# A change to a kernel

A Trainium2 kernel in Tile. Each change is traced through the code before it is run; then its result is given, and at the end why.

## The inputs

From the reference program:

~~~python
kernel_name = 'mk_perceiver_d1_seqx_r2_31ae89'
~~~

The reference program's inputs, by name, type and shape:

~~~text
x: float32 [16, 128, 512]
ctx_1024: float32 [16, 2048, 512]
L0_attn_Wq_down: float32 [512, 1024]
L0_attn_Wk_down: float32 [512, 1024]
L0_attn_Wv_down: float32 [512, 1024]
L0_attn_Wq_up_c: float32 [64, 16]
L0_attn_Wq_up_e: float32 [64, 16]
L0_attn_Wk_up_c: float32 [64, 16]
L0_attn_Wk_up_e: float32 [64, 16]
L0_attn_Wv_up: float32 [64, 32]
L0_attn_Wc: float32 [512, 512]
L0_ffn_Wr: float32 [8, 512]
L0_ffn_A: float32 [8, 64, 512]
L0_ffn_Bw: float32 [8, 512, 64]
~~~

## The kernel

This version passes the check below.

~~~python
import math
from contextlib import ExitStack
import numpy as np
import concourse.bass as bass
import concourse.tile as tile
from concourse import bacc, mybir
from concourse._compat import with_exitstack
from concourse.bass_utils import run_bass_kernel_spmd
F32 = mybir.dt.float32
I32 = mybir.dt.int32
U32 = mybir.dt.uint32
AF = mybir.ActivationFunctionType
ALU = mybir.AluOpType
AX = mybir.AxisListType
PSUM = bass.MemoryType.PSUM
P = 128
B, S, V, D = 16, 128, 2048, 512
H, L, DH = 16, 64, 32
DE = DH // 2
Q = P // 32
E, R = 8, 64
KC = D // P
VC = V // 512
HC = H // 4
TOP = 2
EPS = 1e-5
SCALE = 1.0 / math.sqrt(DH)
NEG = -1e30
C_ID, C_MASK, C_COS, C_SIN = 0, 128, 256, 384
C_ONE, C_TWO, C_ONER, C_TWOR, C_RANK, C_P = 514, 515, 516, 517, 518, 519
C_N = 520
PARTNERS = [i ^ 1 for i in range(DH)]
def constants():
    c = np.zeros((P, C_N), np.float32)
    c[:, C_ID : C_ID + P] = np.eye(P)
    c[:, C_MASK : C_MASK + P] = np.where(np.tril(np.ones((S, S), bool)), 0.0, NEG)
    inv = (1.0 / np.float32(10000.0) ** (np.arange(0, DE, 2, dtype=np.float32) / DE)).astype(np.float32)
    freqs = np.arange(S, dtype=np.float32)[:, None] * inv[None, :]
    emb = np.concatenate((freqs, freqs), axis=-1)
    cos, sin = np.ones((DH, S), np.float32), np.zeros((DH, S), np.float32)
    cos[DE:] = np.cos(emb).T
    sin[DE:] = np.sin(emb).T * np.tile(np.array([-1.0, 1.0], np.float32), DE // 2)[:, None]
    c[:, C_COS : C_COS + S] = np.tile(cos, (4, 1))
    c[:, C_SIN : C_SIN + S] = np.tile(sin, (4, 1))
    at = np.arange(P)
    c[:, C_ONE], c[:, C_TWO] = at < R, at >= R
    c[:, C_ONER], c[:, C_TWOR] = R * (at < R), R * (at >= R)
    c[:, C_RANK], c[:, C_P] = at % R, at
    return c
@with_exitstack
def perceiver_block(ctx: ExitStack, tc: tile.TileContext, io: dict, out: bass.AP):
    nc = tc.nc
    const = ctx.enter_context(tc.tile_pool(name="const", bufs=1))
    p1 = ctx.enter_context(tc.tile_pool(name="p1", bufs=1))
    p2 = ctx.enter_context(tc.tile_pool(name="p2", bufs=2))
    p3 = ctx.enter_context(tc.tile_pool(name="p3", bufs=3))
    p4 = ctx.enter_context(tc.tile_pool(name="p4", bufs=4))
    ps_sc = ctx.enter_context(tc.tile_pool(name="ps_sc", bufs=2, space=PSUM))
    ps_av = ctx.enter_context(tc.tile_pool(name="ps_av", bufs=2, space=PSUM))
    ps_acc = ctx.enter_context(tc.tile_pool(name="ps_acc", bufs=4, space=PSUM))
    dram = ctx.enter_context(tc.tile_pool(name="dram", bufs=2, space=bass.MemoryType.DRAM))
    cst = const.tile([P, C_N], F32, name="cst")
    nc.scalar.dma_start(cst[:, : C_MASK], io["consts"][:, : C_MASK])
    nc.gpsimd.dma_start(cst[:, C_MASK :], io["consts"][:, C_MASK :])
    ident = cst[:, C_ID : C_ID + P]
    ones = const.tile([P, P], F32, name="ones")
    nc.gpsimd.memset(ones, 1.0)
    mhalf = const.tile([P, 1], F32, name="mhalf")
    nc.gpsimd.memset(mhalf, -0.5)
    pT = const.tile([P, Q, H, 32], F32, name="pT")
    nc.gpsimd.memset(pT, 0.0)
    class InOrder:
        def __init__(self, engine):
            self.engine = engine
        def __getattr__(self, name):
            issue = getattr(self.engine, name)
            return lambda *args, **kwargs: tc.keep_in_program_order(issue(*args, **kwargs))
    pe, dve, act, pool, sp = map(InOrder, (nc.tensor, nc.vector, nc.scalar, nc.gpsimd, nc.sync))
    matmul, transpose, load = pe.matmul, pe.transpose, sp.dma_start
    def bank(of, tag, name):
        return of.tile([P, 512], F32, tag=tag, name=name)
    def column(at):
        return cst[:, at : at + 1]
    def early(b):
        return b < 2
    def late(b):
        return b >= B - 2
    class Norm:
        def __init__(self, src, name, n=P, tag="h", mixed=False, hT=None, by_act=False):
            self.src, self.name, self.n, self.tag, self.mixed, self.hT = src, name, n, tag, mixed, hT
            self.by_act = by_act
        def moments(self, later=False):
            n = self.n
            stats = p2.tile([P, 6], F32, tag="stats", name=f"st_{self.name}")[:n]
            dve.bn_stats(stats, self.src)
            self.mv = p2.tile([P, 2], F32, tag="mv", name=f"mv_{self.name}")[:n]
            dve.bn_aggr(self.mv, stats)
            return self if later else self.root()
        def root(self):
            n = self.n
            self.rstd = p2.tile([P, 1], F32, tag="rstd", name=f"rs_{self.name}")[:n]
            pool.tensor_scalar_add(self.rstd, self.mv[:, 1:2], EPS)
            pool.tensor_tensor(self.rstd, self.rstd, mhalf[:n], ALU.pow)
            if self.by_act:
                self.shift = p2.tile([P, 1], F32, tag="shift", name=f"sh_{self.name}")
                pool.tensor_scalar(
                    self.shift, self.mv[:, 0:1], self.rstd, -1.0, ALU.mult, ALU.mult
                )
            return self
        def rows(self):
            of = p2 if self.tag == "h" else p1
            self.h = of.tile([P, D], F32, tag=self.tag, name=f"{self.tag}_{self.name}")[: self.n]
            to, of = self.h, self.src
            if self.by_act:
                act.activation(to, of, AF.Identity, bias=self.shift, scale=self.rstd)
                return self
            if self.mixed:
                to = to.rearrange("p (c a j) -> p c a j", c=KC, j=Q)
                of = of.rearrange("p (c j a) -> p c a j", c=KC, j=Q)
            dve.tensor_scalar(to, of, self.mv[:, 0:1], self.rstd, ALU.subtract, ALU.mult)
            return self
        def turned(self):
            of, tag = self.hT
            self.hT = of.tile([P, Q, KC, 32], F32, tag=tag, name=f"{tag}_{self.name}")
            if self.mixed:
                tr = bank(ps_acc, "acc", f"tr_{self.name}")
                for c in range(KC):
                    transpose(tr[:, c * P : (c + 1) * P], self.h[:, c * P : (c + 1) * P], ident)
                act.copy(
                    self.hT.rearrange("p i c b -> p c i b"),
                    tr.rearrange("p (c i b) -> p c i b", c=KC, i=Q),
                )
                return self.hT
            t = p2.tile([P, Q, KC, 32], F32, tag="turn", name=f"turn_{self.name}")
            dve.transpose(
                t.rearrange("p j c b -> p c j b"),
                self.h.rearrange("p (c j a) -> p c j a", c=KC, j=Q),
            )
            d = dram.tile([P, Q, P], F32, tag="turn", name=f"d_{self.name}")
            sp.dma_start(d, t.rearrange("p j c b -> p j (c b)"))
            sp.dma_start(
                self.hT.rearrange("p i c b -> p i (c b)"),
                d.rearrange("(i a) j f -> (a j) i f", i=Q),
            )
            return self.hT
    w, down = {}, {}
    up = const.tile([P, 3, DH], F32, name="up")
    def load_weight(n, tag="ctxT"):
        down[n] = []
        for g in range(2):
            t = p4.tile([P, 4, D], F32, tag=tag, name=f"down_{n}_{g}")
            load(
                t, io[f"W{n}_downT"][g * 512 : (g + 1) * 512].rearrange("(a p) c -> p a c", p=P)
            )
            down[n].append(t)
    def fold_products(i, n, g):
        banks = [bank(ps_acc, "acc", f"fold_{n}_{g}_{j}") for j in range(2)]
        for a in range(4):
            for j, ps in enumerate(banks):
                rows = slice(j * L, (j + 1) * L)
                matmul(
                    ps[a * DH : (a + 1) * DH, :], up[rows, i, :], down[n][g][rows, a, :],
                    start=True, stop=True,
                )
        folded = []
        for j, ps in enumerate(banks):
            t = p2.tile([P, D], F32, tag=("h", "turn")[j], name=f"folded_{n}_{g}_{j}")
            (dve.tensor_copy if j else act.copy)(t, ps)
            folded.append(t)
        return folded
    def fold_turned(n, g, folded):
        if n not in w:
            w[n] = const.tile([P, KC, D], F32, name=f"w_{n}")
        by_head = w[n].rearrange("p c (g a j e) -> p c g a j e", g=2, a=4, j=2)
        for j, t in enumerate(folded):
            tr = bank(ps_sc, "sc", f"tr_fold_{n}_{g}_{j}")
            for c in range(KC):
                transpose(tr[:, c * P : (c + 1) * P], t[:, c * P : (c + 1) * P], ident)
            (dve.tensor_copy if j else act.copy)(
                by_head[:, :, g, :, j, :], tr.rearrange("p (c a e) -> p c a e", c=KC, a=4)
            )
    xs, turned_cts, cts = {}, {}, {}
    def load_x(b):
        if b < B:
            xs[b] = p3.tile([P, D], F32, tag="x", name=f"x_{b}")
            load(xs[b], io["x"][b])
    def load_turned(b, v):
        if b < B:
            t = p4.tile([P, KC, 512], F32, tag="ctxT", name=f"ctxT_{b}_{v}")
            load(t, io["ctxT"][b, v])
            turned_cts[b, v] = t
    def load_ctx(b, v):
        if b < B:
            t = p4.tile([P, 4, D], F32, tag="ctx", name=f"ctx_{b}_{v}")
            load(
                t, io["ctx"][b, v * 512 : (v + 1) * 512].rearrange("(p j) d -> p j d", j=4)
            )
            cts[b, v] = t
    norms, hTs = {}, {}
    mores, halves_of, state = {}, {}, {}
    scs, mxs, psc, parts, dens, rdens, avs, spreads, trs = ({} for _ in range(9))
    x1s, x2s, projected, partners, turned_qk, values, hTvs = ({} for _ in range(7))
    atts, ys, yTs, os_, routes, mids, ffns = ({} for _ in range(7))
    def norm1(b):
        norms[1, b] = Norm(xs[b], f"1_{b}", mixed=early(b), hT=(p2, "hT1"), by_act=b > 2).moments()
    def turn(n, b):
        hTs[n, b] = norms[n, b].turned()
    def score(b, v, js=range(4)):
        ct, hT = turned_cts[b, v], hTs[1, b]
        if 0 in js:
            psc[b, v] = bank(ps_sc, "sc", f"psc_{b}_{v}").rearrange("p (j t) -> p j t", j=4)
        ps = psc[b, v]
        for j in js:
            for c in range(KC):
                matmul(
                    ps[:, j, :], ct[:, c, j * P : (j + 1) * P], hT[:, :, c, :],
                    start=(c == 0), stop=(c == KC - 1),
                )
    def keep_score(b, v):
        if v == 0:
            scs[b] = p1.tile([P, VC, 4, S], F32, tag="blocks" if b == 1 else "sc", name=f"sc_{b}")
            mxs[b] = p1.tile([P, 4, S], F32, tag="mx", name=f"mx_{b}")
        sc, mx, ps = scs[b], mxs[b], psc.pop((b, v))
        act.copy(sc[:, v], ps)
        if 0 < v < VC - 1:
            dve.tensor_tensor(mx, ps, mx if v > 1 else sc[:, 0], ALU.max)
        if v == VC - 1:
            most = p1.tile([P, S], F32, tag="most", name=f"most_{b}")
            for to, in0, in1 in (
                (mx[:, 2:], ps[:, 2:], mx[:, 2:]), (ps[:, :2], ps[:, :2], mx[:, :2]),
                (mx[:, 3], ps[:, 1], mx[:, 3]), (ps[:, 0], ps[:, 0], mx[:, 2]), (most, ps[:, 0], mx[:, 3]),
            ):
                dve.tensor_tensor(to, in0, in1, ALU.max)
            mxs[b] = most
    def scored(b, v):
        score(b, v)
        keep_score(b, v)
    def turn_max(b):
        trs[b] = bank(ps_acc, "acc", f"tr_m_{b}")
        transpose(trs[b][:, :S], mxs.pop(b), ident)
    def most(b):
        nm = p2.tile([P, 1], F32, tag="nm", name=f"nm_{b}")
        dve.tensor_reduce(nm, trs.pop(b)[:, :S], AX.X, ALU.max, negate=True)
        trs[b] = nm
    def spread(b):
        spreads[b] = bank(ps_acc, "acc", f"spread_{b}")
        transpose(spreads[b][:, :S], trs.pop(b).to_broadcast([P, P]), ident)
    def less(b, v):
        sc = scs[b]
        dve.tensor_tensor(
            sc[:, v], sc[:, v], spreads[b][:, None, :S].to_broadcast([P, 4, S]), ALU.add
        )
    def power(b, v):
        act.activation(scs[b][:, v], scs[b][:, v], AF.Exp)
    def sums(b, by=dve):
        sc = scs[b]
        part = p1.tile([P, S], F32, tag="part", name=f"part_{b}")
        parts[b] = part
        if by_halves(b):
            of = halves_of[b]
            dve.tensor_reduce(
                part.rearrange("p (m t) -> p m t", m=2),
                of[:, :2].rearrange("p m v k t -> p m t (v k)"), AX.X, ALU.add,
            )
            return
        t = p1.tile([P, 4, S], F32, tag="first", name=f"sums_{b}")
        for v in range(1, VC):
            by.tensor_tensor(t, sc[:, v], t if v > 1 else sc[:, 0], ALU.add)
        by.tensor_tensor(t[:, :2], t[:, :2], t[:, 2:], ALU.add)
        by.tensor_tensor(part, t[:, 0], t[:, 1], ALU.add)
    HT, HD = S // 2, D // 2
    def by_halves(b):
        return 1 < b < B - 1
    def context_halves(b, v, by=pool):
        if not by_halves(b):
            return
        ct = cts[b, v]
        b11, b12, b21, b22 = (ct[:, 2 * k : 2 * k + 2, n * HD : (n + 1) * HD] for k in (0, 1) for n in (0, 1))
        more = p4.tile([P, 3, 2, HD], F32, tag="more", name=f"more_{b}_{v}")
        by.tensor_tensor(more[:, 1], b22, b12, ALU.subtract)
        by.tensor_tensor(b12, b12, b11, ALU.subtract)
        by.tensor_tensor(more[:, 0], b22, b12, ALU.subtract)
        by.tensor_tensor(more[:, 2], b21, more[:, 0], ALU.subtract)
        mores[b, v] = more
    def token_halves(b):
        sc = scs[b]
        a11, a12, a21, a22 = (
            sc[:, :, 2 * k : 2 * k + 2, m * HT : (m + 1) * HT] for m in (0, 1) for k in (0, 1)
        )
        t = p1.tile([P, 4, VC, 2, HT], F32, tag="blocks", name=f"blocks_{b}")
        pool.tensor_tensor(t[:, 0], a11, a12, ALU.add)
        dve.tensor_tensor(t[:, 1], a21, a22, ALU.add)
        dve.tensor_tensor(a21, a11, a21, ALU.subtract)
        dve.tensor_tensor(t[:, 2], t[:, 1], a11, ALU.subtract)
        pool.tensor_tensor(t[:, 3], t[:, 0], t[:, 1], ALU.subtract)
        halves_of[b] = t
    def attend_halves(b, v, parts=(0, 1)):
        sc, ct, more, t = scs[b], cts[b, v], mores[b, v], halves_of.get(b)
        if (v, parts[0]) == (0, 0):
            avs[b] = [bank(ps_av, "av", f"av_{b}_{i}") for i in range(2)]
        one, two = avs[b]
        low, high = slice(0, HT), slice(HT, S)
        left, right = slice(0, HD), slice(HD, D)
        of_k = []
        if 0 in parts:
            of_k = [(
                (low, left, one, sc[:, v, k, low], ct[:, k, left]),
                (high, left, two, sc[:, v, 2 + k, high], more[:, 2, k]),
            ) for k in range(2)]
        if 1 in parts:
            of_k += [(
                (low, left, two, sc[:, v, 2 + k, low], ct[:, 2 + k, left]),
                (high, left, one, t[:, 2, v, k], more[:, 0, k]),
                (low, right, two, t[:, 3, v, k], ct[:, 2 + k, right]),
                (high, right, two, t[:, 1, v, k], ct[:, k, right]),
            ) for k in range(2)]
        for k, products in enumerate(of_k):
            for at, cols, ps, tokens, features in products:
                matmul(
                    ps[at, cols], tokens, features,
                    start=(v == 0 and k % 2 == 0 and cols == left),
                    stop=(v == VC - 1 and k % 2 == 1 and cols == right),
                )
        if 1 in parts:
            for k, at in enumerate((low, high)):
                matmul(
                    one[at, right], sc[:, v, k, high], more[:, 1, k], start=False, stop=(v == VC - 1)
                )
    def attended(b):
        if not by_halves(b):
            return
        one, _ = avs[b]
        first = p1.tile([P, 2, HD], F32, tag="first", name=f"first_{b}")
        moved = p1.tile([P, 2, HD], F32, tag="moved", name=f"moved_{b}")
        act.copy(moved[HT:], one[:HT].rearrange("p (n d) -> p n d", n=2))
        act.copy(first[:HT, 0], one[:HT, :HD])
        state[b] = first, moved
    def halves_of_product(b):
        return (ps.rearrange("p (n d) -> p n d", n=2) for ps in avs[b])
    def begin_join(b):
        if not by_halves(b):
            return
        (one, two), (first, moved) = halves_of_product(b), state[b]
        dve.tensor_tensor(moved[HT:], one[HT:], moved[HT:], ALU.add)
        dve.tensor_tensor(two[HT:], two[HT:], moved[HT:, :1].to_broadcast([HT, 2, HD]), ALU.add)
        act.copy(first[:HT, 1], two[HT:, 1])
    def joined(b):
        if not by_halves(b):
            return
        (one, two), (first, moved) = halves_of_product(b), state.pop(b)
        dve.tensor_tensor(two[HT:], two[HT:], moved[HT:, 1:].to_broadcast([HT, 2, HD]), ALU.add)
        dve.tensor_tensor(two[:HT], two[:HT], first[:HT], ALU.add)
    def attend(b, v, parts=(0, 1)):
        if by_halves(b):
            return attend_halves(b, v, parts)
        if parts == (0,):
            return
        sc, ct = scs[b], cts[b, v]
        if v == 0:
            avs[b] = bank(ps_av, "av", f"av_{b}")
        for j in range(4):
            matmul(
                avs[b], sc[:, v, j, :], ct[:, j, :],
                start=(v == 0 and j == 0), stop=(v == VC - 1 and j == 3),
            )
    def whole(b):
        dens[b] = bank(ps_acc, "acc", f"den_{b}")
        transpose(dens[b][:, :P], parts.pop(b), ident)
    def portion(b):
        rdens[b] = p2.tile([P, 1], F32, tag="rden", name=f"rden_{b}")
        dve.tensor_reduce(rdens[b], dens.pop(b)[:, :P], AX.X, ALU.add)
        dve.reciprocal(rdens[b], rdens[b])
    def x1_of(b):
        of = avs.pop(b)
        if by_halves(b):
            of = of[1]
        x1s[b] = p2.tile([P, D], F32, tag="x1", name=f"x1_{b}")
        dve.scalar_tensor_tensor(x1s[b], of, rdens.pop(b), xs.pop(b), ALU.mult, ALU.add)
        norms[2, b] = Norm(x1s[b], f"2_{b}", mixed=b in (0, B - 1), hT=(p1, "hT2"), by_act=0 < b < B - 1).moments()
    def project(b, n, ms=range(HC)):
        hT = hTs[2, b]
        if 0 in ms:
            projected[n, b] = bank(ps_acc, "acc", f"{n}_{b}")
        ps = projected[n, b]
        for m in ms:
            for c in range(KC):
                matmul(
                    ps[:, m * P : (m + 1) * P], w[n][:, c, m * P : (m + 1) * P], hT[:, :, c, :],
                    start=(c == 0), stop=(c == KC - 1),
                )
    def rotate(b, n, by=pool):
        ps = projected.pop((n, b))
        partner = p1.tile([P, HC, S], F32, tag=f"{n}P", name=f"{n}P_{b}")
        dve.stream_shuffle(partner.rearrange("p c t -> p (c t)"), ps, PARTNERS)
        ps = ps.rearrange("p (c t) -> p c t", c=HC)
        dve.tensor_tensor(
            ps, ps, cst[:, None, C_COS : C_COS + S].to_broadcast([P, HC, S]), ALU.mult
        )
        by.tensor_tensor(
            partner, partner, cst[:, None, C_SIN : C_SIN + S].to_broadcast([P, HC, S]), ALU.mult
        )
        partners[n, b] = ps, partner
    def rotated(b, n):
        ps, partner = partners.pop((n, b))
        turned_qk[n, b] = p1.tile([P, HC, S], F32, tag=f"{n}T", name=f"{n}T_{b}")
        dve.tensor_tensor(turned_qk[n, b], ps, partner, ALU.add)
    def order_tokens(b, copy=pool.tensor_copy):
        hTvs[b] = p1.tile([P, KC, S], F32, tag="hTv", name=f"hTv_{b}")
        copy(
            hTvs[b].rearrange("p c (i b) -> p c i b", i=Q),
            hTs[2, b].rearrange("p i c b -> p c i b"),
        )
    def project_v(b):
        hT = hTvs.pop(b)
        ps = bank(ps_acc, "acc", f"v_{b}")
        for c in range(KC):
            matmul(ps, hT[:, c, :], w["v"][:, c, :], start=(c == 0), stop=(c == KC - 1))
        projected["v", b] = ps
    def keep_v(b):
        values[b] = p1.tile([P, D], F32, tag="vv", name=f"vv_{b}")
        act.copy(values[b], projected.pop(("v", b)))
    def compare(b):
        qT, kT = turned_qk.pop(("q", b)), turned_qk.pop(("k", b))
        pss = [
            bank(*((ps_sc, "sc") if j < 2 else (ps_acc, "acc")), f"pss_{b}_{j}") for j in range(4)
        ]
        for c in range(HC):
            for j, ps in enumerate(pss):
                of = slice(j * DH, (j + 1) * DH)
                matmul(
                    ps[:, c * S : (c + 1) * S], qT[of, c, :], kT[of, c, :], start=True, stop=True
                )
        atts[b] = (
            p1.tile([P, H, S], F32, tag="att", name=f"att_{b}"),
            p2.tile([P, H], F32, tag="nmx", name=f"nmx_{b}"),
            p2.tile([P, H], F32, tag="sm", name=f"sm_{b}"),
            p2.tile([P, H], F32, tag="rsm", name=f"rsm_{b}"),
            pss,
        )
    def powers(b, g):
        att, nmx, sm, rsm, pss = atts[b]
        hs = slice(4 * g, 4 * g + 4)
        dve.scalar_tensor_tensor(
            att[:, hs, :],
            pss[g].rearrange("p (h t) -> p h t", h=4), SCALE,
            cst[:, None, C_MASK : C_MASK + S].to_broadcast([P, 4, S]),
            ALU.mult, ALU.add,
        )
        dve.tensor_reduce(nmx[:, hs], att[:, hs, :], AX.X, ALU.max, negate=True)
        for i in range(hs.start, hs.stop):
            act.activation(
                att[:, i, :], att[:, i, :], AF.Exp,
                bias=nmx[:, i : i + 1], accum_out=sm[:, i : i + 1],
            )
    def divided(b, g, by=pool):
        att, nmx, sm, rsm, pss = atts[b]
        hs = slice(4 * g, 4 * g + 4)
        dve.reciprocal(rsm[:, hs], sm[:, hs])
        if by is act:
            for i in range(hs.start, hs.stop):
                act.activation(att[:, i, :], att[:, i, :], AF.Copy, scale=rsm[:, i : i + 1])
            return
        by.tensor_tensor(
            att[:, hs, :], att[:, hs, :], rsm[:, hs, None].to_broadcast([P, 4, S]), ALU.mult
        )
    def turn_probs(b, i):
        att = atts[b][0]
        for j in range(i + 1):
            dve.transpose(
                pT[j * 32 : (j + 1) * 32, i], att[i * 32 : (i + 1) * 32, :, j * 32 : (j + 1) * 32]
            )
    def turn_heads(b, g):
        att = atts[b][0]
        tr = bank(ps_acc, "acc", f"tr_p_{b}_{g}")
        for k in range(4):
            transpose(tr[:, k * P : (k + 1) * P], att[:, 4 * g + k, :], ident)
        act.copy(
            pT[:, :, 4 * g : 4 * g + 4, :].rearrange("p i h b -> p h i b"),
            tr.rearrange("p (h i b) -> p h i b", h=4, i=Q),
        )
    def heads(b):
        vv = values[b]
        ys[b] = bank(ps_acc, "acc", f"y_{b}")
        for c in range(HC):
            for j in range(4):
                at, n = c * P + j * DH, 4 * j + c
                matmul(
                    ys[b][j * DH : (j + 1) * DH, c * P : (c + 1) * P],
                    vv[:, at : at + DH], pT[:, :, n, :], start=True, stop=True,
                )
    def keep_heads(b):
        yTs[b] = p1.tile([P, HC, S], F32, tag="yT", name=f"yT_{b}")
        act.copy(yTs[b], ys.pop(b).rearrange("p (c t) -> p c t", c=HC))
    def join(b, cs=range(HC)):
        yT = yTs[b]
        if 0 in cs:
            os_[b] = bank(ps_acc, "acc", f"o_{b}")
        for c in cs:
            matmul(os_[b], yT[:, c, :], w["c"][:, c, :], start=(c == 0), stop=(c == HC - 1))
    def x2_of(b, later=False):
        x2s[b] = p2.tile([P, D], F32, tag="x2", name=f"x2_{b}")
        dve.tensor_tensor(x2s[b], os_.pop(b), x1s[b], ALU.add)
        norms[3, b] = Norm(x2s[b], f"3_{b}", mixed=late(b), hT=(p2, "hT3"), by_act=b < B - 2).moments(later)
    def rows(n, b):
        norms[n, b].rows()
    def residual(b):
        x2, h = x2s[b], norms[3, b].h
        if late(b):
            x2 = x2.rearrange("p (c j a) -> p c a j", c=KC, j=Q)
            h = h.rearrange("p (c a j) -> p c a j", c=KC, j=Q)
        pool.tensor_tensor(x2, x2, h, ALU.add)
    def small(b, n, tag, dtype=F32):
        return p2.tile([P, n], dtype, tag=f"g_{tag}", name=f"g_{tag}_{b}")
    parts_of, logits, chosen = {}, {}, {}
    def shares(b, first=None):
        share, part = small(b, E * KC, "share"), small(b, E, "part")
        share = share.rearrange("p (e c) -> p e c", e=E)
        if first is None:
            first = hTs[3, b][:, 0, :, 0]
        (dve if late(b) else pool).tensor_tensor(
            share, w["r"].rearrange("p c e -> p e c"),
            first[:, None, :].to_broadcast([P, E, KC]), ALU.mult,
        )
        dve.tensor_reduce(part, share, AX.X, ALU.add)
        parts_of[b] = part
    def logit(b):
        logits[b] = bank(ps_acc, "acc", f"lg_{b}")
        matmul(logits[b][:, :E], ones, parts_of.pop(b), start=True, stop=True)
    def choose(b):
        z, top, best = small(b, E, "z"), small(b, 8, "top"), small(b, 8, "best", U32)
        dve.tensor_copy(z, logits.pop(b)[:, :E])
        dve.max(top, z)
        dve.max_index(best, top, z)
        at, row, picked = small(b, TOP, "at"), small(b, 1, "row"), small(b, 1, "rows", I32)
        blocks = small(b, TOP, "blocks", I32)
        dve.tensor_copy(at, best[:, :TOP])
        by = dve if late(b) else pool
        by.tensor_scalar(blocks, at, float(P), column(C_P), ALU.mult, ALU.add)
        by.tensor_scalar(row, at[:, 1:2], column(C_TWOR), column(C_RANK), ALU.mult, ALU.add)
        by.tensor_scalar(picked, at[:, 0:1], column(C_ONER), row, ALU.mult, ALU.add)
        nm, ex = small(b, 1, "nm"), small(b, 1, "ex")
        dve.tensor_scalar_mul(nm, top[:, 0:1], -1.0)
        act.activation(ex, top[:, 1:2], AF.Exp, bias=nm)
        chosen[b] = blocks, picked, ex
    def fetch(b):
        blocks, picked, ex = chosen[b]
        spare = b == B - 1
        each = p1.tile(
            [P, TOP, KC * R], F32, tag="blocks" if spare else "each", name=f"each_{b}"
        )
        for i in range(TOP):
            pool.indirect_dma_start(
                each[:, i, :], None, io["A"],
                bass.IndirectOffsetOnAxis(ap=blocks[:, i : i + 1], axis=0),
            )
        wb = p1.tile([P, D], F32, tag="first" if spare else "wb", name=f"wb_{b}")
        pool.indirect_dma_start(
            wb, None, io["BT"], bass.IndirectOffsetOnAxis(ap=picked, axis=0)
        )
        routes[b] = each, wb
    def gate(b):
        blocks, picked, ex = chosen.pop(b)
        dn, gate = small(b, 1, "dn"), small(b, 1, "gate")
        dve.tensor_scalar_add(dn, ex, 1.0)
        dve.reciprocal(dn, dn)
        dve.tensor_scalar(gate, ex, column(C_TWO), column(C_ONE), ALU.mult, ALU.add)
        dve.tensor_scalar(gate, gate, dn, None, ALU.mult)
        chosen[b] = gate
    def column_of(row, name):
        tr = bank(ps_acc, "acc", f"tr_{name}")
        for c in range(KC):
            matmul(tr[:, c : c + 1], row[:, c * P : (c + 1) * P], ones[:1, :1], start=True, stop=True)
        return tr[:, :KC]
    def first_value(b):
        column = column_of(values[b][:1, :], f"v0_{b}")
        v0 = small(b, KC, "v0")
        dve.tensor_copy(v0, column)
        state["v0"] = v0
    def first_joined(b):
        acc, v0 = bank(ps_acc, "acc", f"o0_{b}"), state["v0"]
        for c in range(KC):
            matmul(acc[:1, :], v0[:, c : c + 1], w["c"][:, c, :], start=(c == 0), stop=(c == KC - 1))
        row = p1.tile([1, D], F32, tag="moved", name=f"row_{b}")
        dve.tensor_tensor(row, acc[:1, :], x1s[b][:1, :], ALU.add)
        state["h"] = Norm(row, f"row_{b}", 1, "mx", mixed=True).moments()
    def first_turned(b):
        state["h"].rows()
    def first_shares(b):
        shares(b, column_of(state["h"].h, f"row_{b}"))
    paired = {}
    def pair(b):
        paired[b] = p1.tile([P, KC, TOP, R], F32, tag="moved", name=f"paired_{b}")
        act.copy(paired[b].rearrange("p c i r -> p i c r"), routes[b][0].rearrange("p i (c r) -> p i c r", c=KC))
    def middle(b):
        each, wb = routes[b]
        ps = bank(ps_acc, "acc", f"mid_{b}")
        for c in range(KC):
            if b in paired:
                matmul(
                    ps[:, :S], paired[b][:, c].rearrange("p i r -> p (i r)"), hTs[3, b][:, :, c, :],
                    start=(c == 0), stop=(c == KC - 1),
                )
                continue
            for i in range(TOP):
                matmul(
                    ps[i * R : (i + 1) * R, :S], each[:, i, c * R : (c + 1) * R],
                    hTs[3, b][:, :, c, :], start=(c == 0), stop=(c == KC - 1),
                )
        mids[b] = p2.tile([P, S], F32, tag="mid", name=f"mid_{b}")
        act.activation(mids[b], ps[:, :S], AF.Copy, scale=chosen.pop(b))
    def widen(b, cols=slice(0, D)):
        ffns[b] = bank(ps_acc, "acc", f"ffn_{b}_{cols.start}")
        matmul(ffns[b][:, cols], mids[b], routes[b][1][:, cols], start=True, stop=True)
    def end(b, cols=slice(0, D)):
        res = x2s[b]
        dve.tensor_tensor(res[:, cols], ffns[b][:, cols], res[:, cols], ALU.add)
        (sp if late(b) else pool).dma_start(out[b][:, cols], res[:, cols])
    def opened(b):
        norm1(b)
        rows(1, b)
        turn(1, b)
    def softened(b):
        turn_max(b)
        most(b)
    def shifted(b):
        spread(b)
        for v in range(VC):
            less(b, v)
            power(b, v)
        sums(b)
    load_x(0)
    load_turned(0, 0)
    load_x(1)
    for v in range(1, VC):
        load_turned(0, v)
    load_turned(1, 0)
    load_ctx(0, 0)
    load_turned(1, 1)
    load_turned(1, 2)
    load_ctx(0, 1)
    load_turned(1, 3)
    load_ctx(0, 2)
    load_ctx(0, 3)
    load(up, io["up"])
    norm1(0)
    warm = bank(ps_acc, "acc", "warm")
    for i in range(8):
        matmul(warm[:, :P], ones, ones, start=True, stop=True)
    rows(1, 0)
    turn(1, 0)
    score(0, 0)
    norm1(1)
    rows(1, 1)
    keep_score(0, 0)
    scored(0, 1)
    turn(1, 1)
    scored(0, 2)
    scored(0, 3)
    scored(1, 0)
    softened(0)
    scored(1, 1)
    shifted(0)
    scored(1, 2)
    scored(1, 3)
    load_weight("q")
    load_weight("k")
    attend(0, 0)
    attend(0, 1)
    softened(1)
    load_weight("v", "ctx")
    attend(0, 2)
    whole(0)
    portion(0)
    spread(1)
    for v in range(VC):
        less(1, v)
        power(1, v)
    attend(0, 3)
    load_x(2)
    load_x(3)
    for v in (0, 1):
        load_ctx(1, v)
    for v in (0, 1):
        load_turned(2, v)
    for v in (2, 3):
        load_ctx(1, v)
    for v in (2, 3):
        load_turned(2, v)
    w["c"] = const.tile([P, KC, D], F32, name="w_c")
    load(w["c"], io["Wc"].rearrange("(c p) n -> p c n", p=P))
    w["r"] = const.tile([P, KC, E], F32, name="w_r")
    load(w["r"], io["WrT"].rearrange("(c p) n -> p c n", p=P))
    halves = [(i, n, g) for i, n in enumerate(("q", "k", "v")) for g in range(2)]
    ready = None
    for at, (i, n, g) in enumerate(halves):
        folded = fold_products(i, n, g)
        if ready:
            fold_turned(*ready)
        ready = (n, g, folded)
        if at == 0:
            x1_of(0)
        if at == 1:
            rows(2, 0)
        if at == 3:
            turn(2, 0)
            order_tokens(0)
    fold_turned(*ready)
    sums(1)
    norm1(2)
    rows(1, 2)
    turn(1, 2)
    for b in range(B - 2):
        l, a, s = b - 1, b + 1, b + 2
        if b:
            turn_max(a)
            most(a)
            x2_of(l)
        project(b, "q", [0, 1])
        if b:
            spread(a)
            for v in range(VC):
                less(a, v)
                power(a, v)
            load_x(s + 1)
            load_turned(s, 3)
        order_tokens(b, act.copy)
        if b:
            rows(3, l)
        project(b, "q", [2, 3])
        rotate(b, "q")
        project(b, "k")
        rotate(b, "k")
        if b:
            turn(3, l)
        project_v(b)
        keep_v(b)
        rotated(b, "q")
        rotated(b, "k")
        attend(a, 0, (0,))
        compare(b)
        attend(a, 1, (0,))
        if by_halves(a):
            token_halves(a)
        powers(b, 0)
        attend(a, 0, (1,))
        powers(b, 1)
        if b:
            shares(l)
        context_halves(a, 3)
        powers(b, 2)
        divided(b, 0)
        attend(a, 1, (1,))
        powers(b, 3)
        if b:
            logit(l)
        divided(b, 1)
        load_ctx(a + 1, 0)
        load_ctx(a + 1, 1)
        attend(a, 2)
        load_ctx(a + 1, 2)
        divided(b, 2)
        if b:
            sums(a)
        divided(b, 3, act)
        if b:
            choose(l)
            fetch(l)
            residual(l)
        if s + 1 < B:
            norm1(s + 1)
        attend(a, 3)
        load_ctx(a + 1, 3)
        whole(a)
        attended(a)
        turn_probs(b, 0)
        begin_join(a)
        if b:
            gate(l)
        turn_probs(b, 1)
        joined(a)
        portion(a)
        x1_of(a)
        score(s, 0)
        load_turned(s + 1, 0)
        keep_score(s, 0)
        turn_probs(b, 2)
        if b:
            pair(l)
        rows(2, a)
        score(s, 1)
        load_turned(s + 1, 1)
        keep_score(s, 1)
        turn(2, a)
        turn_probs(b, 3)
        if s + 1 < B:
            rows(1, s + 1)
            turn(1, s + 1)
        context_halves(a + 1, 0)
        context_halves(a + 1, 1)
        score(s, 2)
        load_turned(s + 1, 2)
        if b:
            middle(l)
        keep_score(s, 2)
        score(s, 3)
        heads(b)
        if b:
            widen(l)
            end(l)
        keep_heads(b)
        context_halves(a + 1, 2)
        keep_score(s, 3)
        join(b)
    y, z = B - 2, B - 1
    l = y - 1
    turn_max(z)
    most(z)
    x2_of(l)
    project(y, "q", [0])
    rows(3, l)
    spread(z)
    for v in range(VC):
        less(z, v)
        power(z, v)
    project(y, "q", [1, 2, 3])
    order_tokens(y)
    turn(3, l)
    residual(l)
    rotate(y, "q")
    project(y, "k")
    rotated(y, "q")
    rotate(y, "k")
    attend(z, 0)
    rotated(y, "k")
    attend(z, 1)
    compare(y)
    sums(z, pool)
    powers(y, 0)
    powers(y, 1)
    attend(z, 2)
    powers(y, 2)
    whole(z)
    powers(y, 3)
    portion(z)
    divided(y, 0)
    attend(z, 3)
    x1_of(z)
    project_v(y)
    keep_v(y)
    shares(l)
    logit(l)
    divided(y, 1)
    rows(2, z)
    turn(2, z)
    order_tokens(z)
    choose(l)
    fetch(l)
    turn_heads(y, 0)
    turn_heads(y, 1)
    divided(y, 2, dve)
    divided(y, 3, dve)
    project(z, "q")
    rotate(z, "q", dve)
    rotated(z, "q")
    gate(l)
    turn_heads(y, 2)
    turn_heads(y, 3)
    project(z, "k")
    rotate(z, "k", dve)
    rotated(z, "k")
    heads(y)
    keep_heads(y)
    project_v(z)
    keep_v(z)
    compare(z)
    powers(z, 0)
    first_value(z)
    powers(z, 1)
    powers(z, 2)
    divided(z, 0)
    powers(z, 3)
    first_joined(z)
    middle(l)
    join(y)
    first_turned(z)
    divided(z, 1)
    turn_heads(z, 0)
    first_shares(z)
    divided(z, 2, dve)
    logit(z)
    choose(z)
    fetch(z)
    turn_heads(z, 1)
    turn_heads(z, 2)
    divided(z, 3, dve)
    x2_of(y)
    turn_heads(z, 3)
    widen(l)
    end(l)
    heads(z)
    keep_heads(z)
    rows(3, y)
    turn(3, y)
    shares(y)
    join(z, [0, 1])
    logit(y)
    join(z, [2, 3])
    choose(y)
    fetch(y)
    gate(z)
    gate(y)
    x2_of(z)
    residual(y)
    rows(3, z)
    middle(y)
    widen(y)
    turn(3, z)
    residual(z)
    end(y)
    middle(z)
    for at in (0, D // 2):
        widen(z, slice(at, at + D // 2))
        end(z, slice(at, at + D // 2))
def up_weights(p):
    up = [np.concatenate((p[f"W{n}_up_c"], p[f"W{n}_up_e"]), axis=1) for n in ("q", "k")]
    up = np.stack(up + [p["Wv_up"]], axis=1)
    return np.concatenate((up, up))
def kernel(**inputs):
    def laid(a):
        return np.ascontiguousarray(a)
    p = {k.removeprefix("L0_attn_").removeprefix("L0_ffn_"): np.asarray(v) for k, v in inputs.items()}
    mixed = np.arange(P).reshape(Q, 32).T.reshape(P)
    order = (np.arange(KC)[:, None] * P + mixed).reshape(D)
    arrays = {
        "x": laid(p["x"]),
        "ctx": laid(p["ctx_1024"]),
        "ctxT": laid(
            p["ctx_1024"][:, :, order].reshape(B, VC, P, 4, KC, P).transpose(0, 1, 5, 4, 3, 2)
        ).reshape(B, VC, P, KC, 512),
        "Wq_downT": laid(p["Wq_down"].T[:, order]),
        "Wk_downT": laid(p["Wk_down"].T[:, order]),
        "Wv_downT": laid(p["Wv_down"].T[:, order]),
        "up": laid(up_weights(p)),
        "Wc": laid(p["Wc"]),
        "WrT": laid(p["Wr"].T[order]),
        "A": laid(p["A"][:, :, order].reshape(E, R, KC, P).transpose(0, 3, 2, 1)).reshape(E * P, KC * R),
        "BT": laid(p["Bw"].transpose(0, 2, 1).reshape(E * R, D)),
        "consts": constants(),
    }
    nc = bacc.Bacc("TRN2", target_bir_lowering=False, num_devices=1, dynamic_dma_scratch_size=8192)
    io = {
        n: nc.dram_tensor(f"in_{n}_dram", a.shape, F32, kind="ExternalInput").ap()
        for n, a in arrays.items()
    }
    out = nc.dram_tensor("out_0_dram", (B, S, D), F32, kind="ExternalOutput").ap()
    with tile.TileContext(nc) as tc:
        perceiver_block(tc, io, out)
    r = run_bass_kernel_spmd(nc, [{f"in_{n}_dram": a for n, a in arrays.items()}], core_ids=[0])
    return r.results[0]["out_0_dram"]
~~~

## The check

Each version is built for the chip and then run in the instruction-level simulator with its race detector on. The run must end, and the outputs must be finite and agree with the reference within bounds. A version can fail by a data race, a semaphore race, a deadlock, NaN or inf, wrong values, a read of memory that it has not written, or a refusal by the build. The simulator fills memory that was never written with NaN and refuses most reads of bytes that still belong to an earlier tile. Tile gives a tile its slot at its first write; tiles of one tag take their slots in the order in which the code first writes them, while other ready work may be reordered; a deadlock over slots is found when the kernel is built. The race detector takes semaphore waits and drains, with what follows from them, as order. Queue order serves between TensorE's matmuls and transposes, except in the row-tile case below; on another engine it does not order a compute instruction's write after an earlier compute instruction's read, whatever the distance. It also counts as data races, when nothing orders them, two engines on one PSUM bank and 32-partition quadrant, reads included; two matmuls from different row tiles of one tiling mode into one bank and quadrant; and two Pool instructions in which different Q7 cores both read or both write the same 16 partitions, the cores being counted from each operand's start partition. A wait on an engine's compute instruction covers its earlier compute instructions. Most reads of SBUF or PSUM bytes last written under another tensor's name are refused, padding included.

## Change 1, to the kernel above

~~~diff
--- before.py
+++ after.py
@@ -469,18 +469,19 @@
             dve.transpose(
                 pT[j * 32 : (j + 1) * 32, i], att[i * 32 : (i + 1) * 32, :, j * 32 : (j + 1) * 32]
             )
-    def turn_heads(b, g):
+    ACC, AV, SC = (ps_acc, "acc"), (ps_av, "av"), (ps_sc, "sc")
+    def turn_heads(b, g, of=ACC, copy=act.copy):
         att = atts[b][0]
-        tr = bank(ps_acc, "acc", f"tr_p_{b}_{g}")
+        tr = bank(*of, f"tr_p_{b}_{g}")
         for k in range(4):
             transpose(tr[:, k * P : (k + 1) * P], att[:, 4 * g + k, :], ident)
-        act.copy(
+        copy(
             pT[:, :, 4 * g : 4 * g + 4, :].rearrange("p i h b -> p h i b"),
             tr.rearrange("p (h i b) -> p h i b", h=4, i=Q),
         )
-    def heads(b):
+    def heads(b, of=ACC):
         vv = values[b]
-        ys[b] = bank(ps_acc, "acc", f"y_{b}")
+        ys[b] = bank(*of, f"y_{b}")
         for c in range(HC):
             for j in range(4):
                 at, n = c * P + j * DH, 4 * j + c
@@ -773,9 +774,9 @@
         whole(a)
         attended(a)
         turn_probs(b, 0)
+        if b:
+            gate(l)
         begin_join(a)
-        if b:
-            gate(l)
         turn_probs(b, 1)
         joined(a)
         portion(a)
@@ -824,95 +825,94 @@
         power(z, v)
     project(y, "q", [1, 2, 3])
     order_tokens(y)
+    rotate(y, "q")
     turn(3, l)
-    residual(l)
-    rotate(y, "q")
     project(y, "k")
     rotated(y, "q")
     rotate(y, "k")
     attend(z, 0)
     rotated(y, "k")
+    compare(y)
+    powers(y, 0)
     attend(z, 1)
-    compare(y)
+    powers(y, 1)
+    residual(l)
+    shares(l)
     sums(z, pool)
-    powers(y, 0)
-    powers(y, 1)
+    powers(y, 2)
     attend(z, 2)
-    powers(y, 2)
+    logit(l)
+    powers(y, 3)
+    divided(y, 0)
+    choose(l)
+    divided(y, 1)
     whole(z)
-    powers(y, 3)
+    fetch(l)
+    attend(z, 3)
     portion(z)
-    divided(y, 0)
-    attend(z, 3)
     x1_of(z)
     project_v(y)
     keep_v(y)
-    shares(l)
-    logit(l)
-    divided(y, 1)
     rows(2, z)
     turn(2, z)
     order_tokens(z)
-    choose(l)
-    fetch(l)
+    gate(l)
+    divided(y, 2, dve)
+    divided(y, 3, dve)
     turn_heads(y, 0)
     turn_heads(y, 1)
-    divided(y, 2, dve)
-    divided(y, 3, dve)
     project(z, "q")
-    rotate(z, "q", dve)
+    rotate(z, "q")
+    turn_heads(y, 2, AV, dve.tensor_copy)
+    project(z, "k")
     rotated(z, "q")
-    gate(l)
-    turn_heads(y, 2)
-    turn_heads(y, 3)
-    project(z, "k")
-    rotate(z, "k", dve)
+    rotate(z, "k")
+    project_v(z)
+    keep_v(z)
     rotated(z, "k")
+    compare(z)
+    powers(z, 0)
+    turn_heads(y, 3, AV)
+    first_value(z)
+    powers(z, 1)
     heads(y)
     keep_heads(y)
-    project_v(z)
-    keep_v(z)
-    compare(z)
-    powers(z, 0)
-    first_value(z)
-    powers(z, 1)
     powers(z, 2)
-    divided(z, 0)
-    powers(z, 3)
-    first_joined(z)
     middle(l)
     join(y)
+    powers(z, 3)
+    widen(l)
+    x2_of(y)
+    divided(z, 0)
+    first_joined(z)
+    rows(3, y)
+    divided(z, 1)
+    turn(3, y)
+    end(l)
     first_turned(z)
-    divided(z, 1)
-    turn_heads(z, 0)
+    turn_heads(z, 0, AV)
+    turn_heads(z, 1, AV)
+    divided(z, 2, dve)
+    shares(y)
+    logit(y)
+    divided(z, 3, dve)
+    turn_heads(z, 2, AV)
+    turn_heads(z, 3, AV, dve.tensor_copy)
+    choose(y)
+    fetch(y)
+    heads(z)
+    keep_heads(z)
     first_shares(z)
-    divided(z, 2, dve)
     logit(z)
     choose(z)
     fetch(z)
-    turn_heads(z, 1)
-    turn_heads(z, 2)
-    divided(z, 3, dve)
-    x2_of(y)
-    turn_heads(z, 3)
-    widen(l)
-    end(l)
-    heads(z)
-    keep_heads(z)
-    rows(3, y)
-    turn(3, y)
-    shares(y)
-    join(z, [0, 1])
-    logit(y)
-    join(z, [2, 3])
-    choose(y)
-    fetch(y)
+    gate(y)
     gate(z)
-    gate(y)
+    residual(y)
+    join(z)
+    middle(y)
     x2_of(z)
-    residual(y)
     rows(3, z)
-    middle(y)
     widen(y)
     turn(3, z)
     residual(z)
~~~

### Trace

1. The diff, hunk by hunk.
- `turn_heads` gains `of` and `copy`; its bank may come from `ps_acc` (4 banks), `ps_av` (2) or `ps_sc` (2), and its evacuation into `pT` may run on ACT or DVE. `heads` gains `of`, never passed.
- In the loop, `gate(l)` moves ahead of `begin_join(a)`; tags `g_dn` and `g_gate`, DVE only.
- The tail (y=14, z=15, l=13) is reordered. `residual(13)`, `shares(13)`, `logit(13)`, `choose(13)`, `fetch(13)` and `gate(13)` move; `compare(14)` and `powers(14, ·)` move among the `attend(15, ·)` calls; `rotate(z, ·)` goes back to Pool.
- `project_v(z)`, `keep_v(z)`, `compare(z)` and `powers(z, 0)` move ahead of `turn_heads(y, 3, AV)` and `heads(y)`; `first_value(z)` and `powers(z, 1)` also come ahead of `heads(y)`. Tags `vv`, `att`, `acc`, `av`, `sc`.
- After that, `widen(l)`, `x2_of(y)`, `rows(3, y)`, `turn(3, y)` and `choose(y)` come earlier; the `z` routing and the joins are reordered.

2. New names. `ACC, AV, SC` are bound from pools already open, before the `def` whose defaults use `ACC`. `act.copy` and `dve.tensor_copy` go through `InOrder`, so each call is `tc.keep_in_program_order(...)`. DVE reading fp32 PSUM and writing the SBUF tile `pT` is legal, and the views are both `p h i b`, of size 128, 4, 4, 32. This closes.

3. `gate(l)` in the loop. It reads `ex` from `choose(l)` and pops `chosen[l]`, after `fetch(l)` has taken its indices. `middle(l)` pops the new `chosen[l]` later. Nothing in `begin_join` reads those tiles. Closed.

4. Does Pool in `rotate(z, "q")` touch PSUM? `by.tensor_tensor(partner, partner, cst...)` has `partner` and `cst` in SBUF; the multiplication on `ps` stays on `dve`. Closed.

5. `acc` banks in the first part of the tail, in first-write order: tr_m_15, q_14, spread_15, k_14, pss_14_2, pss_14_3, lg_13, den_15, v_14, tr_2_15. With four slots, pss_14_2 wants tr_m_15 gone (read by `most(z)`), pss_14_3 wants spread_15 (last read by `less(z, 3)`), lg_13 wants q_14 (last read in `rotated(y, "q")`), den_15 wants k_14 (`rotated(y, "k")`), v_14 wants pss_14_2 (`powers(y, 2)`), and tr_2_15 wants pss_14_3 (`powers(y, 3)`). Each last reader is written earlier in the code. Closed.

6. `av` banks: av_14_0, av_14_1, av_15, then tr_p_14_2 from `turn_heads(y, 2, AV, dve.tensor_copy)`. The last reader of av_14_1 is `x1_of(14)` in the loop. The next, tr_p_14_3, wants av_15, last read by `x1_of(z)`, which is earlier. Closed.

7. `residual(l)` moved after `powers(y, 1)`: it reads `norms[3, 13].h` (tag `h`, 2 slots). The next `h` tile is that of `rows(2, z)`, later. `turn(3, l)` has already read the same `h`, and `residual` writes only `x2`. Closed.

8. Tag `hTv`, one slot: `order_tokens(z)` writes hTv_15 after `project_v(y)` has read hTv_14. Tag `hT2`, one slot: hT2_15 is written after `project(y, ·)` and `order_tokens(y)`. Closed.

9. Tag `att`, one slot. `powers(z, 0)` first writes att_15 on DVE, while `turn_heads(y, 3, AV)`, written later, still reads att_14. Does that close a cycle by itself? DVE would wait for the PE transposes of tr_p_14_3. Those come after `compare(z)` on PE. `compare(z)` needs `rotated(z, "q")` and `rotated(z, "k")`, which are ahead of `powers(z, 0)` on DVE, and banks whose readers are earlier: of the last `acc` tiles, tr_p_14_0, tr_p_14_1, q_15 and k_15 are drained by earlier work, though v_15 is drained by `keep_v(z)`. So PE can reach the transposes, and on this tag alone the wait ends.

10. Tag `vv`: `values[b] = p1.tile([P, D], F32, tag="vv", ...)`, and `p1` has `bufs=1`. `keep_v(y)` fills vv_14. Its reader is `heads(y)`, by `vv[:, at : at + DH]` with `vv = values[b]`. In the old tail the order was `heads(y)`, `keep_heads(y)`, `project_v(z)`, `keep_v(z)`. The new order is:
`project_v(z)`, `keep_v(z)`, `rotated(z, "k")`, `compare(z)`, `powers(z, 0)`, `turn_heads(y, 3, AV)`, `first_value(z)`, `powers(z, 1)`, `heads(y)`.
Does `keep_v(z)` need the one slot while vv_14 is live? `act.copy(values[b], projected.pop(("v", b)))` is the first write of vv_15, so it takes a slot there. The slot is freed only once every accessor of vv_14 is done, including the 16 matmuls of `heads(y)`.

11. Can `heads(y)` run before that copy? On PE, `pe.matmul` keeps program order. Ahead of `heads(y)` stand the four matmuls of `first_value(z)`, through `column_of(values[b][:1, :], ...)` with b=15, and they read vv_15. They need `keep_v(z)`. The cycle is: ACT copy into vv_15 → slot of vv_14 → PE `heads(14)` → PE `first_value(15)` ahead of it → ACT copy into vv_15.

12. Is there a way around through ACT? A second cycle is there as well. `heads(y)` reads `pT[:, :, n, :]` for n = 12 to 15, which come from the `act.copy` of `turn_heads(y, 3, AV)` (only its bank is `AV`; the default copy is ACT). In ACT's program order that copy comes after `keep_v(z)`. So `heads(14)` waits for a copy queued behind the instruction that waits for `heads(14)`. Either cycle is enough. The freedom to reorder ready work does not help: both engines' instructions go through `InOrder`.

13. Could vv_15 get another slot, or an overwrite in place? `p1` has one slot per tag, and no other pool holds `vv`. Had the copy gone ahead, `heads(14)` would read batch 15's values, but slot allocation does not permit that.

14. The rest, briefly. The `moved` and `mx` tags (`first_joined(z)`) follow the last `pair` and the last maxima. `each` and `wb` for y follow `middle(l)` and `widen(l)`. `fetch(z)` uses `blocks` and `first`, whose earlier users are done. No earlier fault was found.

15. Weighing. The `vv` cycle does not depend on timing, is fixed by program order on PE and ACT, and is met while slots are assigned during the build, before any value or race can be examined. The single-slot `att` overlap merely adds a wait. The forecast is a deadlock over the `vv` slot at `keep_v(z)`.

Verdict before the run: it deadlocks (chance of passing: 3 in 100).

### Result

The version deadlocked.

~~~text
DeadlockException: Deadlock detected!
Tile vv_15_7334 (needed by I-7335, InstTensorCopy from kernel.py::77) is waiting for a slot of tag 'vv' of pool 'p1' (bufs=1); all of that tag's slots are held by vv_14_7244.
If the tiles on a line above must be live at the same time, raise bufs= for their tag or give some of them another tag.
  line 956, in kernel: with tile.TileContext(nc) as tc:
~~~

## Trying a fix

Steps 10 to 12 found this fault. The message's waiting vv_15_7334 is first written by I-7335, the `act.copy` of `keep_v(z)`; vv_14_7244 holds the only 'vv' slot of 'p1' (bufs=1) until `heads(y)`, queued behind `first_value(z)`. A repair can place vv_15 elsewhere; the spent `hTv` slot has the same size.

~~~diff
--- before.py
+++ after.py
@@ -418,5 +418,5 @@
         projected["v", b] = ps
     def keep_v(b):
-        values[b] = p1.tile([P, D], F32, tag="vv", name=f"vv_{b}")
+        values[b] = p1.tile([P, D], F32, tag="hTv" if b == B - 1 else "vv", name=f"vv_{b}")
         act.copy(values[b], projected.pop(("v", b)))
     def compare(b):
~~~

The last use of hTv_15 is `project_v(z)`, whose product `keep_v(z)` needs anyway, so the new slot wait adds no cycle, and no later `hTv` tile exists. Both tiles take 2048 bytes per partition, so space is unchanged. vv_14 stays whole for `heads(y)`. The `att` overlap and the `acc` and `av` orders recount without a cycle. The main risk is a second slot fault or a race further down the reordered tail, which the deadlock hid. Chance of passing: 86 in 100.

The patched version passed the check.

The pass confirms that vv_15 in the `hTv` slot ends the deadlock, and that neither the single-slot `att` overlap nor the rest of the tail hid a second fault from this check; the patched version was not run on a chip. The patch cures the fault. It adds no wait beyond one that `keep_v(z)` already has on `project_v(z)`, takes no more space, and keeps the whole reordering.

## Why change 1 failed

A slot of a one-slot tag passes on only when the old tile's last reader is done, so nothing which that reader waits for, by its data or by its place on an in-order queue, may itself wait for the new tile's first write. This follows from the check's slot rules and from `tc.keep_in_program_order`. The passing kernel had `heads(y)` and `keep_heads(y)` before `project_v(z)` and `keep_v(z)`, so one slot was enough.

On a chip. The build stops while the instructions are being ordered, so no program exists and nothing reaches a chip.

The trace in hindsight. Steps 10 to 12 decided it. The message confirms the tile, the tag and the holder; it does not say which of the two cycles the builder met.

The first result did not test step 9, that the `att` overlap alone ends. The patched version keeps that overlap, with `powers(z, 0)` still ahead of `turn_heads(y, 3, AV)`, and it passed, so the run bears step 9 out. It also shows that the tags of steps 5 to 8 and 14 hold no deadlock; it does not test each count there.

To carry over. When code is reordered so that a new tile is first written before the last read of the old tile whose slot it needs, follow what that last reader waits for, by data and by order on each in-order engine. If the chain reaches the new tile's first write, it is a deadlock. Two short forms are a reader of the new tile ahead of the old tile's last reader on the same in-order engine, and a producer for that last reader behind the new write on the same in-order engine.
